# A change to a kernel

A Trainium2 kernel in Tile for eight cores. Each change is traced through the code before it is run; then its result is given, and at the end why.

## The inputs

From the reference program:

~~~python
kernel_name = 'mk_prb_d1_jaxref_r8_2a11e2'
_drawn_inputs = setup_float32
def setup_float32(seed: int=0):
    np.random.seed(seed)
    _w = jnp.asarray
    def _L0_attn_setup():
        import jax, jax.numpy as jnp
        import numpy as np
        NUM_HEADS = 16
        def _rope_tables(seq_len, head_dim, dtype):
            pos = jnp.arange(seq_len, dtype=jnp.float32)
            inv = jnp.power(10000.0, -2.0 * jnp.arange(head_dim // 2, dtype=jnp.float32) / head_dim)
            ang = pos[:, None] * inv[None, :]
            cos = jnp.repeat(jnp.cos(ang), 2, axis=-1).astype(dtype)
            sin = jnp.repeat(jnp.sin(ang), 2, axis=-1).astype(dtype)
            return (cos[None, None], sin[None, None])
        def _rotate_half_interleaved(x):
            x2 = jnp.stack([-x[..., 1::2], x[..., ::2]], axis=-1)
            return x2.reshape(x.shape)
        key = jax.random.key(0)
        k0, k1, k2, k3 = jax.random.split(key, 4)
        B, N, C = (2, 256, 128)
        s = 1.0 / np.sqrt(C)
        return {'x': jax.random.normal(k0, (B, N, C), dtype=jnp.float32), 'Wq': jax.random.normal(k1, (C, C), dtype=jnp.float32) * s, 'Wk': jax.random.normal(k2, (C, C), dtype=jnp.float32) * s, 'Wv': jax.random.normal(k3, (C, C), dtype=jnp.float32) * s}
    _L0_attn_in = _L0_attn_setup()
    def _L0_ffn_setup():
        import jax, jax.numpy as jnp
        import numpy as np
        B, S, E, H, NE, TOP_K = (4, 256, 128, 256, 8, 2)
        key = jax.random.key(0)
        ks = jax.random.split(key, 5)
        s = 0.02
        return {'x': jax.random.normal(ks[0], (B, S, E), jnp.float32), 'w1': jax.random.normal(ks[1], (NE, E, H), jnp.float32) * s, 'b1': jnp.zeros((NE, H), jnp.float32), 'w2': jax.random.normal(ks[2], (NE, H, H), jnp.float32) * s, 'b2': jnp.zeros((NE, H), jnp.float32), 'w3': jax.random.normal(ks[3], (NE, H, E), jnp.float32) * s, 'b3': jnp.zeros((NE, E), jnp.float32), 'gate_w': jax.random.normal(ks[4], (E, NE), jnp.float32) * s, 'gate_b': jnp.zeros((NE,), jnp.float32)}
    _L0_ffn_in = _L0_ffn_setup()
    _d = {'L0_attn_x': _L0_attn_in['x'], 'L0_attn_Wq': _L0_attn_in['Wq'], 'L0_attn_Wk': _L0_attn_in['Wk'], 'L0_attn_Wv': _L0_attn_in['Wv'], 'L0_ffn_w1': _L0_ffn_in['w1'], 'L0_ffn_b1': _L0_ffn_in['b1'], 'L0_ffn_w2': _L0_ffn_in['w2'], 'L0_ffn_b2': _L0_ffn_in['b2'], 'L0_ffn_w3': _L0_ffn_in['w3'], 'L0_ffn_b3': _L0_ffn_in['b3'], 'L0_ffn_gate_w': _L0_ffn_in['gate_w'], 'L0_ffn_gate_b': _L0_ffn_in['gate_b']}
    _x0 = _d['L0_attn_x']
    _d['L0_attn_x'] = jax.random.normal(jax.random.fold_in(jax.random.key(0), 1), (4, 1024, 128), dtype=_x0.dtype)
    del _x0
    return _d
def setup_float32(seed=0):
    import zlib
    import numpy as np
    out = dict(_drawn_inputs(seed))
    spreads = {'L0_ffn_b1': (0.0, 0.8),
     'L0_ffn_b2': (0.0, 0.8),
     'L0_ffn_b3': (0.0, 0.333),
     'L0_ffn_gate_b': (0.0, 0.47)}
    factors = {'L0_ffn_w1': 8.0, 'L0_ffn_w2': 8.0, 'L0_ffn_w3': 8.0, 'L0_ffn_gate_w': 2.893}
    for name, (base, spread) in spreads.items():
        noise = np.random.default_rng([zlib.crc32(name.encode()), seed]).standard_normal(out[name].shape)
        drawn = base * np.exp(spread * noise) if base else spread * noise
        out[name] = jnp.asarray(drawn.astype(out[name].dtype))
    for name, factor in factors.items():
        out[name] = (out[name] * factor).astype(out[name].dtype)
    return out
def setup_inputs():
    return {k: jnp.asarray(v).astype(jnp.bfloat16) for k, v in setup_float32(0).items()}
~~~

## The kernel

This version passes the check below.

~~~python
import contextlib
import numpy as np
import ml_dtypes
from concourse import mybir
import concourse.bass as bass
ACTF = mybir.ActivationFunctionType
ALU = mybir.AluOpType
AX = mybir.AxisListType
F32 = mybir.dt.float32
BF = mybir.dt.bfloat16
XA = (("core_a", "core_b"), None, None)
NH, D, C, NE, HID = 16, 8, 128, 8, 256
BS, NB = 64, 24
NS = BS * NB
HS = NS // 2
I32 = mybir.dt.int32
I16 = mybir.dt.int16
def input_shard_spec():
    return {"L0_attn_x": XA}
def _consts():
    bf = ml_dtypes.bfloat16
    inv = np.power(10000.0, -2.0 * np.arange(4, dtype=np.float32) / 8).astype(np.float32)
    freq = inv[(np.arange(128) % 8) // 2]
    tab = np.zeros((128, 2, 2, 512), np.float32)
    col = np.arange(512)
    tok = (col % 128) * 4 + col // 128
    for h in range(2):
        ang = ((h * 512 + tok).astype(np.float32)[None, :] * freq[:, None]).astype(np.float32)
        tab[:, 0, h] = np.cos(ang)
        tab[:, 1, h] = np.sin(ang)
    ident = np.eye(128, dtype=np.float32)
    mask = np.zeros((128, 4), np.float32)
    mask[np.arange(128), (np.arange(128) % 32) // 8] = 1.0
    cb = np.zeros((128, 272), np.float32)
    cb[:, 0:128] = ident
    cb[:, 128:256] = np.arange(128)[:, None] < np.arange(128)[None, :]
    e = np.arange(8)
    cb[0:8, 256:264] = BS * (e[:, None] < e[None, :])
    cb[0:8, 264:272] = e[:, None] <= e[None, :]
    return tab.astype(bf), cb.astype(bf), mask
def kernel(tc, ins, outs):
    with contextlib.ExitStack() as ctx:
        _body(ctx, tc, ins, outs)
def _body(ctx, tc, ins, outs):
    nc = tc.nc
    tab_np, idb_np, mask_np = _consts()
    tab_d = nc.inline_tensor(tab_np, name="rope_tab")
    idb_d = nc.inline_tensor(idb_np, name="ident_bf")
    mask_d = nc.inline_tensor(mask_np, name="mask_f32")
    x = ins["L0_attn_x"]
    out = outs[0]
    wp = ctx.enter_context(tc.sbuf_pool(name="w", bufs=1))
    sp = ctx.enter_context(tc.sbuf_pool(name="s", bufs=2))
    every = wp.tile([128, 8, 512], BF, name="every")
    fin = wp.tile([128, 4, C], BF, name="fin")
    with contextlib.ExitStack() as c2:
        c2.enter_context(tc.manual_schedule())
        _compute(c2, tc, ins, x, wp, sp, fin, tab_d, idb_d, mask_d)
    with tc.collective(replica_groups=[list(range(8))], shared_outs=[every[:]], sems=1) as cc:
        (recv,) = cc.sems
        cc.remote_dma_broadcast_einops(every[:], fin[:].rearrange("p i c -> p (i c)"), remote_sem=recv, repeat="R p f -> S p R f")
        cc.wait_inc(recv, 16, acquire=[every[:]])
    nc.sync.dma_start(out=out[:, :, :].rearrange("b (h p i) c -> p (b h) (i c)", h=2, i=4), in_=every[:])
def _compute(ctx, tc, ins, x, wp, sp, fin, tab_d, idb_d, mask_d):
    nc = tc.nc
    V, A, T, G = nc.vector, nc.scalar, nc.tensor, nc.gpsimd
    pp = ctx.enter_context(tc.psum_pool(name="ps", bufs=1))
    def mtile(shape, dt, name):
        return pp.tile(shape, dt, tag="M", bufs=1, name=name)
    def stile(name):
        return pp.tile([128, 3, 512], F32, tag="S", bufs=2, name=name)
    xin = wp.tile([128, 2, 4, C], BF, name="xin")
    wqkv = wp.tile([128, 3, C], BF, name="wqkv")
    cb = wp.tile([128, 272], BF, name="cb")
    idb, tri, tri8 = cb[:, 0:128], cb[:, 128:256], cb[0:8, 256:272]
    tab = wp.tile([128, 2, 2, 512], BF, name="tab")
    mask = wp.tile([128, 4], F32, name="mask")
    wall = wp.tile([128, NE, 1024], BF, name="wall")
    gw = wp.tile([128, NE], BF, name="gw")
    b12 = wp.tile([128, 2, HID], BF, name="b12")
    gb = wp.tile([128, NE], BF, name="gb")
    b3 = wp.tile([NE, C], BF, name="b3")
    nc.sync.dma_start(out=xin[:], in_=x[0, :, :].rearrange("(h p i) c -> p h i c", h=2, i=4))
    A.dma_start(out=wqkv[:, 0, :], in_=ins["L0_attn_Wq"][:, :])
    nc.sync.dma_start(out=wqkv[:, 1, :], in_=ins["L0_attn_Wk"][:, :])
    A.dma_start(out=cb[:], in_=idb_d[:, :])
    nc.sync.dma_start(out=tab[:], in_=tab_d[:, :, :, :])
    A.dma_start(out=wqkv[:, 2, :], in_=ins["L0_attn_Wv"][:, :])
    G.dma_start(out=mask[:], in_=mask_d[:, :])
    half_v = V.partition_id() % 2
    G.dma_start(out=gw[:], in_=ins["L0_ffn_gate_w"][:, :])
    V.memset(b12[:], 0.0)
    G.dma_start(out=b12[0:NE, 0, :], in_=ins["L0_ffn_b1"][:, :])
    G.dma_start(out=b12[0:NE, 1, :], in_=ins["L0_ffn_b2"][:, :])
    G.dma_start(out=gb[:], in_=ins["L0_ffn_gate_b"][None, :].to_broadcast([128, NE]))
    G.dma_start(out=b3[:], in_=ins["L0_ffn_b3"][:, :])
    nc.sync.dma_start(out=wall[:, :, 0:256], in_=ins["L0_ffn_w1"][:, :, :].rearrange("e c h -> c e h"))
    for k in range(2):
        nc.sync.dma_start(out=wall[:, :, 256 + k * 256:512 + k * 256], in_=ins["L0_ffn_w2"][:, k * 128:(k + 1) * 128, :].rearrange("e h m -> h e m"))
    for k in range(2):
        nc.sync.dma_start(out=wall[:, :, 768 + k * 128:896 + k * 128], in_=ins["L0_ffn_w3"][:, k * 128:(k + 1) * 128, :].rearrange("e h c -> h e c"))
    ones = wp.tile([128, 128], BF, name="ones")
    eps = wp.tile([128, 1], F32, name="eps")
    warm = wp.tile([128, 1], F32, name="warm")
    V.memset(eps[:], 1e-5)
    V.memset(warm[:], 1.0)
    V.memset(ones[:], 1.0)
    A.activation(warm[:], warm[:], ACTF.Sqrt)
    vaug = wp.tile([128, 8, NH, 32], BF, name="vaug")
    io8 = wp.tile([128, NE], F32, name="io8")
    V.memset(vaug[:].bitcast(mybir.dt.uint32), 0)
    G.memset(vaug[:, :, :, D:D + 1], 1.0)
    G.iota(io8[:], pattern=[[1, NE]], base=0, channel_multiplier=0, allow_small_or_imprecise_dtypes=True)
    ioS = wp.tile([128, NS], I16, name="ioS")
    G.iota(ioS[:], pattern=[[1, NS]], base=0, channel_multiplier=0, allow_small_or_imprecise_dtypes=True)
    ioB = wp.tile([1, NB], F32, name="ioB")
    G.iota(ioB[:], pattern=[[1, NB]], base=0, channel_multiplier=0, allow_small_or_imprecise_dtypes=True)
    xnT = wp.tile([128, 1024], BF, name="xnT")
    xo = [wp.tile([128, 4, C], BF, name=f"xo{h}") for h in range(2)]
    st = [wp.tile([128, 4, 6], F32, name=f"st{h}") for h in range(2)]
    mv = [wp.tile([128, 4, 2], F32, name=f"mv{h}") for h in range(2)]
    sd = [wp.tile([128, 4], F32, name=f"sd{h}") for h in range(2)]
    rs = [wp.tile([128, 4], F32, name=f"rs{h}") for h in range(2)]
    nm = [wp.tile([128, 4], F32, name=f"nm{h}") for h in range(2)]
    xn = [wp.tile([128, 4, C], BF, name=f"xn{h}") for h in range(2)]
    def ln_stats(h):
        V.tensor_copy(xo[h][:], xin[:, bass.ds(half_v if h == 0 else 1 - half_v, 1), :, :].rearrange("p o i c -> p (o i) c"))
        for i in range(4):
            V.bn_stats(out=st[h][:, i, :], in_=xo[h][:, i, :])
        for i in range(4):
            V.bn_aggr(out=mv[h][:, i, :], in_=st[h][:, i, :])
        A.activation(sd[h][:], mv[h][:, :, 1], ACTF.Sqrt, bias=eps[:])
    def ln_rstd(h):
        V.reciprocal(rs[h][:], sd[h][:])
        V.scalar_tensor_tensor(out=nm[h][:], in0=mv[h][:, :, 0], scalar=-1.0, in1=rs[h][:], op0=ALU.mult, op1=ALU.mult)
    def ln_apply(h, i, eng):
        if eng is A:
            A.activation(xn[h][:, i, :], xo[h][:, i, :], ACTF.Identity, scale=rs[h][:, i:i + 1], bias=nm[h][:, i:i + 1])
        else:
            eng.tensor_scalar(out=xn[h][:, i, :], in0=xo[h][:, i, :], scalar1=rs[h][:, i:i + 1], scalar2=nm[h][:, i:i + 1], op0=ALU.mult, op1=ALU.add)
    wps = mtile([128, 3, C], BF, "wps")
    for k in range(3):
        T.transpose(wps[:, k, :], wqkv[:, k, :], idb)
    wt = wp.tile([128, 3, C], BF, name="wt")
    wr = wp.tile([128, 2, C // 2, 2], BF, name="wr")
    ln_stats(0)
    A.activation(wt[:], wps[:], ACTF.Copy)
    wtp = wt[:, 0:2, :].rearrange("p k (j t) -> p k j t", t=2)
    G.tensor_scalar(out=wr[:, :, :, 0], in0=wtp[:, :, :, 1], scalar1=-1.0, scalar2=None, op0=ALU.mult)
    G.tensor_copy(wr[:, :, :, 1], wtp[:, :, :, 0])
    wrf = wr[:].rearrange("p k j t -> p k (j t)")
    ln_rstd(0)
    tp = pp.tile([128, 512], BF, tag="PV", name="tp")
    for i in range(4):
        ln_apply(0, i, V if i % 2 == 0 else A)
    for i in range(4):
        T.transpose(tp[:, i * 128:(i + 1) * 128], xn[0][:, i, :], idb)
    V.tensor_copy(xnT[:, 0:256], tp[:, 0:256])
    A.activation(xnT[:, 256:512], tp[:, 256:512], ACTF.Copy)
    ln_stats(1)
    A.activation(warm[:], warm[:], ACTF.Exp)
    qT = wp.tile([128, 512], BF, name="qT")
    kT = wp.tile([128, 1024], BF, name="kT")
    qm = wp.tile([128, 4, 512], BF, name="qm")
    def tabs(h, c0, n):
        return tab[:, :, bass.ds(half_v if h == 0 else 1 - half_v, 1), c0:c0 + n].rearrange("p a o t -> p (a o) t")
    def qmask(h, eng):
        eng.tensor_scalar(out=qm[:, h, :], in0=qT[:], scalar1=mask[:, h:h + 1], scalar2=None, op0=ALU.mult)
    su = [stile("su0"), stile("su1")]
    for k in range(2):
        for a, w in ((0, wt), (1, wrf)):
            T.matmul(su[k][:, a, :], lhsT=w[:, k, :], rhs=xnT[:, 0:512], start=True, stop=True)
    tpx = su[0][:, 2, :].bitcast(BF)
    for i in range(4):
        T.transpose(tpx[:, i * 128:(i + 1) * 128], xo[0][:, i, :], idb)
    xT = wp.tile([128, 512], BF, name="xT")
    A.activation(xT[:], tpx[:, 0:512], ACTF.Copy)
    rt = sp.tile([128, 2, 512], BF, name="rt")
    V.tensor_tensor(out=rt[:], in0=su[0][:, 0:2, :], in1=tabs(0, 0, 512), op=ALU.mult)
    V.tensor_tensor(out=qT[:], in0=rt[:, 0, :], in1=rt[:, 1, :], op=ALU.add)
    ln_rstd(1)
    for i in range(4):
        ln_apply(1, i, A)
    qmask(0, V)
    for c0 in (0, 256):
        rt = sp.tile([128, 2, 512], BF, name="rt")
        V.tensor_tensor(out=rt[:, :, 0:256], in0=su[1][:, 0:2, c0:c0 + 256], in1=tabs(0, c0, 256), op=ALU.mult)
        V.tensor_tensor(out=kT[:, c0:c0 + 256], in0=rt[:, 0, 0:256], in1=rt[:, 1, 0:256], op=ALU.add)
    for j in range(1, 4):
        qmask(j, G)
    vp = mtile([128, 4, C], F32, "vp")
    def vproj(q, vp):
        for t in range(4):
            kt = 4 * q + t
            T.matmul(vp[:, t, :], lhsT=xnT[:, kt * 128:(kt + 1) * 128], rhs=wt[:, 2, :], start=(t == 0), stop=(t == 3), skip_group_check=True)
    vproj(0, vp)
    gps = su[1][:, 2, 0:40].rearrange("p (i e) -> p i e", e=NE)
    for i in range(4):
        T.matmul(gps[:, i, :], lhsT=xT[:, i * 128:(i + 1) * 128], rhs=gw[:], start=(i == 0), stop=False, skip_group_check=True)
    T.matmul(gps[:, 4, :], lhsT=ones[:], rhs=gw[:], start=False, stop=True, skip_group_check=True)
    lgr = wp.tile([128, 5, NE], F32, name="lgr")
    A.activation(lgr[:], gps, ACTF.Copy)
    A.activation(vaug[:, 0:4, :, 0:D], vp[:].rearrange("p t (h d) -> p t h d", d=D), ACTF.Copy)
    slots = {}
    def at(n):
        def deco(f):
            slots.setdefault(n, []).append(f)
            return f
        return deco
    rk = wp.tile([128, 2, 512], BF, name="rk")
    @at(0)
    def _():
        tp = mtile([128, 512], BF, "tp1")
        for i in range(4):
            T.transpose(tp[:, i * 128:(i + 1) * 128], xn[1][:, i, :], idb)
        V.tensor_copy(xnT[:, 512:1024], tp[:])
    for a in range(2):
        @at(1 + a)
        def _(a=a):
            kp = mtile([128, 512], F32, "kp")
            T.matmul(kp[:], lhsT=(wt, wrf)[a][:, 1, :], rhs=xnT[:, 512:1024], start=True, stop=True)
            V.tensor_tensor(out=rk[:, a, :], in0=kp[:], in1=tabs(1, 0, 512)[:, a, :], op=ALU.mult)
            if a == 1:
                V.tensor_tensor(out=kT[:, 512:1024], in0=rk[:, 0, :], in1=rk[:, 1, :], op=ALU.add)
    @at(3)
    def _():
        vp = mtile([128, 4, C], F32, "vp1")
        vproj(1, vp)
        V.tensor_copy(vaug[:, 4:8, :, 0:D], vp[:].rearrange("p t (h d) -> p t h d", d=D))
    def bc(ap, n):
        return ap.rearrange("p (i o) -> p i o", o=1).to_broadcast([128, 4, n])
    def be(ap):
        return ap.rearrange("p (o e) -> p o e", o=1).to_broadcast([128, 4, NE])
    lg = wp.tile([128, 4, NE], F32, name="lg")
    gt = wp.tile([128, 4, NE], F32, name="gt")
    oh = wp.tile([128, 2, 4, NE], F32, name="oh")
    m8 = wp.tile([128, 4, 8], F32, name="m8")
    i8 = wp.tile([128, 4, 8], mybir.dt.uint32, name="i8")
    i8f = wp.tile([128, 4, 2], F32, name="i8f")
    gx = wp.tile([128, 4, NE + 2], F32, name="gx")
    mb = wp.tile([128, 4, NE], BF, name="mb")
    mpre = wp.tile([128, 5, NE], BF, name="mpre")
    @at(0)
    def _():
        V.tensor_tensor(out=gt[:], in0=be(lgr[:, 4, :]), in1=bc(mv[0][:, :, 0], NE), op=ALU.mult)
        V.tensor_tensor(out=gt[:], in0=lgr[:, 0:4, :], in1=gt[:], op=ALU.subtract)
        V.tensor_tensor(out=gt[:], in0=gt[:], in1=bc(rs[0][:], NE), op=ALU.mult)
        V.tensor_tensor(out=lg[:], in0=gt[:], in1=be(gb[:]), op=ALU.add)
    @at(1)
    def _():
        for i in range(4):
            V.max(out=m8[:, i, :], in_=lg[:, i, :])
        for i in range(4):
            V.max_index(out=i8[:, i, :], in_max=m8[:, i, :], in_values=lg[:, i, :])
        V.tensor_copy(i8f[:], i8[:, :, 0:2])
    @at(2)
    def _():
        for k in range(2):
            V.tensor_tensor(out=oh[:, k], in0=be(io8[:]), in1=i8f[:, :, k:k + 1].to_broadcast([128, 4, NE]), op=ALU.is_equal)
        V.tensor_tensor(out=mb[:], in0=oh[:, 0], in1=oh[:, 1], op=ALU.add)
        V.memset(mpre[:, 0, :], 0.0)
        for i in range(4):
            V.tensor_tensor(out=mpre[:, i + 1, :], in0=mpre[:, i, :], in1=mb[:, i, :], op=ALU.add)
    @at(4)
    def _():
        V.tensor_tensor(out=gx[:, :, 0:NE], in0=lg[:], in1=m8[:, :, 0:1].to_broadcast([128, 4, NE]), op=ALU.subtract)
        V.tensor_tensor(out=gx[:, :, NE:NE + 2], in0=m8[:, :, 0:2], in1=m8[:, :, 0:1].to_broadcast([128, 4, 2]), op=ALU.subtract)
    rk8 = wp.tile([128, 4, NE], F32, name="rk8")
    nbf = wp.tile([NE, 1], BF, name="nbf")
    nbb = wp.tile([NE, 128], BF, name="nbb")
    @at(4)
    def _():
        rp = mtile([128, 40], F32, "rp")
        T.matmul(rp[:, 0:32], lhsT=tri, rhs=mb[:].rearrange("p i e -> p (i e)"), start=True, stop=False, skip_group_check=True)
        T.matmul(rp[:, 0:32], lhsT=ones[:], rhs=mpre[:, 0:4, :].rearrange("p i e -> p (i e)"), start=False, stop=False, skip_group_check=True)
        T.matmul(rp[0:NE, 32:33], lhsT=mpre[:, 4, :], rhs=ones[:, 0:1], start=False, stop=True, skip_group_check=True)
        ni = wp.tile([NE, 1], I32, name="ni")
        V.tensor_scalar(out=ni[:], in0=rp[0:NE, 32:33], scalar1=float(BS - 1), scalar2=None, op0=ALU.add)
        V.tensor_scalar(out=ni[:], in0=ni[:], scalar1=6, scalar2=None, op0=ALU.logical_shift_right)
        V.tensor_copy(nbf[:], ni[:])
        V.tensor_copy(nbb[:], nbf[:].to_broadcast([NE, 128]))
        V.tensor_copy(rk8[:], rp[:, 0:32].rearrange("p (i e) -> p i e", e=NE))
    posf = wp.tile([128, 2, 4], F32, name="posf")
    posi = wp.tile([128, 2, 4], I32, name="posi")
    eoh = wp.tile([128, NS], BF, name="eoh")
    ebi = wp.tile([1, NB], I32, name="ebi")
    bcol = wp.tile([128, 2], F32, name="bcol")
    br = wp.tile([128, 16], F32, name="br")
    V.memset(bcol[:], 0.0)
    @at(5)
    def _():
        bp = mtile([128, 18], F32, "bp")
        T.matmul(bp[:, 0:16], lhsT=nbb[:], rhs=tri8, start=True, stop=False, skip_group_check=True)
        T.matmul(bp[0:NE, 16:17], lhsT=tri8[:, 0:NE], rhs=nbf[:], start=False, stop=False, skip_group_check=True)
        T.matmul(bp[0:NE, 17:18], lhsT=tri8[:, NE:16], rhs=nbf[:], start=False, stop=True, skip_group_check=True)
        V.tensor_copy(br[:], bp[:, 0:16])
        V.tensor_copy(bcol[0:NE, 0:1], bp[0:NE, 16:17])
        V.tensor_scalar(out=bcol[0:NE, 1:2], in0=bp[0:NE, 17:18], scalar1=float(BS), scalar2=None, op0=ALU.mult)
        eb = wp.tile([1, NB, NE], F32, name="eb")
        V.tensor_tensor(out=eb[:], in0=br[0:1, 8:16].rearrange("p (o e) -> p o e", o=1).to_broadcast([1, NB, NE]), in1=ioB[:].rearrange("p (b o) -> p b o", o=1).to_broadcast([1, NB, NE]), op=ALU.is_le)
        ebs = wp.tile([1, NB], F32, name="ebs")
        V.reduce_sum(out=ebs[:], in_=eb[:], axis=AX.X)
        V.tensor_scalar(out=ebi[:], in0=ebs[:], scalar1=float(NE - 1), scalar2=None, op0=ALU.min)
    wblk = wp.tile([128, NB, 1024], BF, name="wblk")
    @at(6)
    def _():
        V.tensor_tensor(out=rk8[:], in0=rk8[:], in1=be(br[:, 0:NE]), op=ALU.add)
        pk = wp.tile([128, 2, 4, NE], F32, name="pk")
        for k in range(2):
            V.tensor_tensor(out=pk[:, k], in0=oh[:, k], in1=rk8[:], op=ALU.mult)
        V.reduce_sum(out=posf[:], in_=pk[:], axis=AX.X)
        V.tensor_copy(posi[:], posf[:])
        for b0 in range(0, NB, 8):
            _, ev = nc.values_load_multi_w_load_instructions(ebi[0:1, b0:b0 + 8], engines=[mybir.EngineType.SP], min_val=0, max_val=NE - 1, skip_runtime_bounds_check_because="the expert index is a clamped count of at most NE - 1")
            for b in range(8):
                nc.sync.dma_start(out=wblk[:, b0 + b, :], in_=wall[:, bass.ds(ev[b], 1), :].rearrange("p o f -> p (o f)"))
        ef = wp.tile([128, NS], BF, name="ef")
        G.tensor_scalar(out=ef[:], in0=ioS[:], scalar1=bcol[:, 0:1], scalar2=None, op0=ALU.is_ge)
        el = wp.tile([128, NS], BF, name="el")
        G.tensor_scalar(out=el[:], in0=ioS[:], scalar1=bcol[:, 1:2], scalar2=None, op0=ALU.is_lt)
        G.tensor_tensor(out=eoh[:], in0=ef[:], in1=el[:], op=ALU.mult)
    xs = wp.tile([128, NS], BF, name="xs")
    for c in range(3):
        ohc = wp.tile([128, 4, 512], BF, name=f"ohc{c}")
        @at(12 + 4 * c)
        def _(c=c, ohc=ohc):
            xp = mtile([128, 512], F32, "xp")
            for i in range(4):
                T.matmul(xp[:], lhsT=xn[0][:, i, :], rhs=ohc[:, i, :], start=(i == 0), stop=(i == 3))
            V.tensor_copy(xs[:, c * 512:(c + 1) * 512], xp[:])
        for i in range(4):
            @at(7 + 4 * c + i)
            def _(c=c, i=i, ohc=ohc):
                it = ioS[:, c * 512:(c + 1) * 512]
                V.tensor_scalar(out=ohc[:, i, :], in0=it, scalar1=posf[:, 0, i:i + 1], scalar2=None, op0=ALU.is_equal)
                V.scalar_tensor_tensor(out=ohc[:, i, :], in0=it, scalar=posf[:, 1, i:i + 1], in1=ohc[:, i, :], op0=ALU.is_equal, op1=ALU.add)
    hid = {}
    def moe_mm(l, h):
        S = stile("hp")
        fl = S[:].rearrange("p b t -> p (b t)")
        bt = b12[:, l, :]
        for c0, c1 in ((0, 512), (512, 768), (768, 1024), (1024, 1536)):
            m, s0 = c0 // HS, c0 % HS
            T.matmul(fl[:, c0:c1], lhsT=bt[:, m * 128:(m + 1) * 128], rhs=eoh[:, h * HS + s0:h * HS + s0 + c1 - c0], start=(c0 % 512 == 0), stop=False, skip_group_check=True)
        for m in range(2):
            for bl in range(NB // 2):
                b = h * (NB // 2) + bl
                c0 = m * HS + bl * BS
                end = (c0 + BS) % 512 == 0
                if l == 0:
                    T.matmul(fl[:, c0:c0 + BS], lhsT=wblk[:, b, m * 128:(m + 1) * 128], rhs=xs[:, b * BS:(b + 1) * BS], start=False, stop=end, skip_group_check=True)
                else:
                    for k in range(2):
                        T.matmul(fl[:, c0:c0 + BS], lhsT=wblk[:, b, 256 + k * 256 + m * 128:384 + k * 256 + m * 128], rhs=hid[0, h][:, k, bl * BS:(bl + 1) * BS], start=False, stop=end and k == 1, skip_group_check=True)
        return S
    def moe_act(l, h, S):
        t = wp.tile([128, 2, HS], BF, name=f"hid{l}{h}")
        A.activation(t[:].rearrange("p k s -> p (k s)"), S[:].rearrange("p b t -> p (b t)"), ACTF.Gelu)
        hid[l, h] = t
    acc = wp.tile([128, 4, C], F32, name="acc")
    att = wp.tile([128, 4, C], F32, name="att")
    ysb = wp.tile([128, NS // 128, C], BF, name="ysb")
    yd = nc.dram_tensor("y_rows", [NS, C], BF)
    ysel = wp.tile([128, 2, 4, C], BF, name="ysel")
    gw2 = wp.tile([128, 4, 2], F32, name="gw2")
    done = []
    def j_of(t, j):
        return t[:].rearrange("p i (g j d) -> p i g j d", g=4, j=4)[:, :, :, j, :]
    def gate_weights():
        gs = wp.tile([128, 4], F32, name="gs")
        V.reduce_sum(out=gs[:], in_=gx[:, :, 0:NE], axis=AX.X)
        V.reciprocal(gs[:], gs[:])
        V.tensor_tensor(out=gw2[:], in0=gx[:, :, NE:NE + 2], in1=bc(gs[:], 2), op=ALU.mult)
    MOE_AT = 23
    for r in range(3):
        @at(MOE_AT + 2 + r)
        def l3(r=r):
            yp = mtile([128, 4, C], F32, "yp")
            for t in range(4):
                T.matmul(yp[:, t, :], lhsT=eoh[0:NE, (4 * r + t) * 128:(4 * r + t + 1) * 128], rhs=b3[:], start=(t == 0), stop=False, skip_group_check=True)
            for t in range(4):
                for u in range(2):
                    b = 2 * (4 * r + t) + u
                    h, bl = divmod(b, NB // 2)
                    for k in range(2):
                        T.matmul(yp[u * 64:u * 64 + 64, t, :], lhsT=hid[1, h][:, k, bl * BS:(bl + 1) * BS], rhs=wblk[:, b, 768 + k * 128:896 + k * 128], start=False, stop=(t == 3 and k == 1), skip_group_check=True)
            V.tensor_copy(ysb[:, 4 * r:4 * r + 4, :], yp[:])
            if r == 2:
                nc.sync.dma_start(out=yd[:, :].rearrange("(t p) c -> p t c", p=128), in_=ysb[:])
                for i in range(4):
                    for k in range(2):
                        G.indirect_dma_start(out=ysel[:, k, i, :], out_offset=None, in_=yd[:, :], in_offset=bass.IndirectOffsetOnAxis(ap=posi[:, k, i:i + 1], axis=0))
    @at(MOE_AT + 17)
    def combine():
        for i in range(4):
            V.scalar_tensor_tensor(out=acc[:, i, :], in0=ysel[:, 0, i, :], scalar=gw2[:, i, 0:1], in1=xo[0][:, i, :], op0=ALU.mult, op1=ALU.add)
            V.scalar_tensor_tensor(out=acc[:, i, :], in0=ysel[:, 1, i, :], scalar=gw2[:, i, 1:2], in1=acc[:, i, :], op0=ALU.mult, op1=ALU.add)
        for j in list(done):
            V.tensor_tensor(out=j_of(fin, j), in0=j_of(att, j), in1=j_of(acc, j), op=ALU.add)
        done.append("all")
    blocks = [(j, kt, g) for j in range(4) for kt in range(8) for g in range(4)]
    groups = [blocks[i:i + 3] for i in range(0, len(blocks), 3)]
    pv, ots, todo, late = {}, {}, [], []
    def do_pv(final=False):
        first = True
        while todo:
            n, (j, kt, g), pt = todo[0]
            if j not in pv:
                if not first and not final:
                    return
                pv[j] = pp.tile([128, 512], F32, tag="PV", name="pv")
            first = False
            todo.pop(0)
            T.matmul(pv[j][32 * g:32 * g + 32, :], lhsT=vaug[:, kt, 4 * g + j, :], rhs=pt[:, n, :], start=(kt == 0), stop=(kt == 7))
            if kt == 7 and g == 3:
                ot = sp.tile([128, 512], BF, name="ot")
                V.tensor_copy(ot[:], pv[j][:])
                late.append((j, ot))
    def finish(j, ot):
        op = mtile([128, 4, 4, 32], BF, "op")
        for i in range(4):
            T.transpose(op[:, i, :, :].rearrange("p g d -> p (g d)"), ot[:, i * 128:(i + 1) * 128], idb)
        rc = sp.tile([128, 4, 4], F32, name="rc")
        V.reciprocal(rc[:], op[:, :, :, D])
        tm = sp.tile([128, 4, 4, D], F32, name="tm")
        dst = tm[:] if "all" in done else j_of(att, j)
        V.tensor_tensor(out=dst, in0=op[:, :, :, 0:D], in1=rc[:].rearrange("p i (g o) -> p i g o", o=1).to_broadcast([128, 4, 4, D]), op=ALU.mult)
        if "all" in done:
            V.tensor_tensor(out=j_of(fin, j), in0=tm[:], in1=j_of(acc, j), op=ALU.add)
        else:
            done.append(j)
    units = groups[:MOE_AT] + [(0, 0), (0, 1), (1, 0), (1, 1)] + groups[MOE_AT:]
    sps = {}
    def do_s(n):
        if n >= len(units):
            return
        if len(units[n]) == 2 and units[n][0] in (0, 1):
            sps[n] = moe_mm(*units[n])
            return
        sps[n] = stile("sps")
        for m, (j, kt, g) in enumerate(units[n]):
            T.matmul(sps[n][:, m, :], lhsT=kT[32 * g:32 * g + 32, kt * 128:(kt + 1) * 128], rhs=qm[32 * g:32 * g + 32, j, :], start=True, stop=True)
    do_s(0)
    do_s(1)
    for n, grp in enumerate(units):
        is_moe = len(grp) == 2 and grp[0] in (0, 1)
        fl = list(late)
        if is_moe:
            if n == MOE_AT:
                A.activation(gx[:], gx[:], ACTF.Exp)
                gate_weights()
            moe_act(*grp, sps[n])
        else:
            pt = sp.tile([128, 3, 512], BF, name="pt", bufs=4)
            L = len(grp)
            A.activation(pt[:, 0:L, :], sps[n][:, 0:L, :], ACTF.Exp, scale=D ** -0.5)
            todo.extend((m, b, pt) for m, b in enumerate(grp))
        do_s(n + 2)
        do_pv()
        for a in fl:
            late.remove(a)
            finish(*a)
        for f in slots.pop(n, []):
            f()
    do_pv(True)
    assert not slots, sorted(slots)
    for a in late:
        finish(*a)
~~~

## The check

Each version is built for the chip and then run in the instruction-level simulator with its race detector on. The run must end, and the outputs must be finite and agree with the reference within bounds. A version can fail by a data race, a semaphore race, a deadlock, NaN or inf, wrong values, a read of memory that it has not written, or a refusal by the build. The simulator fills memory that was never written with NaN and refuses most reads of bytes that still belong to an earlier tile. Tile gives a tile its slot at its first write; tiles of one tag take their slots in the order in which the code first writes them, while other ready work may be reordered; a deadlock over slots is found when the kernel is built.

## Change 1, to the kernel above

~~~diff
--- before.py
+++ after.py
@@ -31,12 +31,15 @@
     ident = np.eye(128, dtype=np.float32)
     mask = np.zeros((128, 4), np.float32)
     mask[np.arange(128), (np.arange(128) % 32) // 8] = 1.0
-    cb = np.zeros((128, 272), np.float32)
+    cb = np.zeros((128, 272 + 256), np.float32)
     cb[:, 0:128] = ident
     cb[:, 128:256] = np.arange(128)[:, None] < np.arange(128)[None, :]
     e = np.arange(8)
     cb[0:8, 256:264] = BS * (e[:, None] < e[None, :])
     cb[0:8, 264:272] = e[:, None] <= e[None, :]
+    for g in range(4):
+        cb[0:8, 272 + 32 * g:280 + 32 * g] = BS * (e[:, None] < e[None, :])
+        cb[0:8, 400 + 32 * g:408 + 32 * g] = BS * (e[:, None] <= e[None, :])
     return tab.astype(bf), cb.astype(bf), mask
 def kernel(tc, ins, outs):
     with contextlib.ExitStack() as ctx:
@@ -71,7 +74,7 @@
         return pp.tile([128, 3, 512], F32, tag="S", bufs=2, name=name)
     xin = wp.tile([128, 2, 4, C], BF, name="xin")
     wqkv = wp.tile([128, 3, C], BF, name="wqkv")
-    cb = wp.tile([128, 272], BF, name="cb")
+    cb = wp.tile([128, 528], BF, name="cb")
     idb, tri, tri8 = cb[:, 0:128], cb[:, 128:256], cb[0:8, 256:272]
     tab = wp.tile([128, 2, 2, 512], BF, name="tab")
     mask = wp.tile([128, 4], F32, name="mask")
@@ -81,17 +84,19 @@
     gb = wp.tile([128, NE], BF, name="gb")
     b3 = wp.tile([NE, C], BF, name="b3")
     nc.sync.dma_start(out=xin[:], in_=x[0, :, :].rearrange("(h p i) c -> p h i c", h=2, i=4))
-    A.dma_start(out=wqkv[:, 0, :], in_=ins["L0_attn_Wq"][:, :])
+    half_a = A.partition_id() % 2
+    nc.sync.dma_start(out=wqkv[:, 0, :], in_=ins["L0_attn_Wq"][:, :])
     nc.sync.dma_start(out=wqkv[:, 1, :], in_=ins["L0_attn_Wk"][:, :])
-    A.dma_start(out=cb[:], in_=idb_d[:, :])
+    nc.sync.dma_start(out=cb[:], in_=idb_d[:, :])
     nc.sync.dma_start(out=tab[:], in_=tab_d[:, :, :, :])
-    A.dma_start(out=wqkv[:, 2, :], in_=ins["L0_attn_Wv"][:, :])
+    nc.sync.dma_start(out=wqkv[:, 2, :], in_=ins["L0_attn_Wv"][:, :])
     G.dma_start(out=mask[:], in_=mask_d[:, :])
     half_v = V.partition_id() % 2
     G.dma_start(out=gw[:], in_=ins["L0_ffn_gate_w"][:, :])
     V.memset(b12[:], 0.0)
-    G.dma_start(out=b12[0:NE, 0, :], in_=ins["L0_ffn_b1"][:, :])
-    G.dma_start(out=b12[0:NE, 1, :], in_=ins["L0_ffn_b2"][:, :])
+    for g in range(4):
+        nc.sync.dma_start(out=b12[32 * g:32 * g + NE, 0, :], in_=ins["L0_ffn_b1"][:, :])
+        nc.sync.dma_start(out=b12[32 * g:32 * g + NE, 1, :], in_=ins["L0_ffn_b2"][:, :])
     G.dma_start(out=gb[:], in_=ins["L0_ffn_gate_b"][None, :].to_broadcast([128, NE]))
     G.dma_start(out=b3[:], in_=ins["L0_ffn_b3"][:, :])
     nc.sync.dma_start(out=wall[:, :, 0:256], in_=ins["L0_ffn_w1"][:, :, :].rearrange("e c h -> c e h"))
@@ -123,10 +128,13 @@
     rs = [wp.tile([128, 4], F32, name=f"rs{h}") for h in range(2)]
     nm = [wp.tile([128, 4], F32, name=f"nm{h}") for h in range(2)]
     xn = [wp.tile([128, 4, C], BF, name=f"xn{h}") for h in range(2)]
+    def half(h, v):
+        return xin[:, bass.ds(v if h == 0 else 1 - v, 1), :, :].rearrange("p o i c -> p (o i) c")
     def ln_stats(h):
-        V.tensor_copy(xo[h][:], xin[:, bass.ds(half_v if h == 0 else 1 - half_v, 1), :, :].rearrange("p o i c -> p (o i) c"))
-        for i in range(4):
-            V.bn_stats(out=st[h][:, i, :], in_=xo[h][:, i, :])
+        xh = half(h, half_v)
+        for i in range(4):
+            V.bn_stats(out=st[h][:, i, :], in_=xh[:, i, :])
+        A.activation(xo[h][:], half(h, half_a), ACTF.Copy)
         for i in range(4):
             V.bn_aggr(out=mv[h][:, i, :], in_=st[h][:, i, :])
         A.activation(sd[h][:], mv[h][:, :, 1], ACTF.Sqrt, bias=eps[:])
@@ -150,13 +158,14 @@
     G.tensor_copy(wr[:, :, :, 1], wtp[:, :, :, 0])
     wrf = wr[:].rearrange("p k j t -> p k (j t)")
     ln_rstd(0)
-    tp = pp.tile([128, 512], BF, tag="PV", name="tp")
+    tps = [pp.tile([128, 256], BF, tag="PV", name="tpa"), mtile([128, 256], BF, "tpb")]
     for i in range(4):
         ln_apply(0, i, V if i % 2 == 0 else A)
-    for i in range(4):
-        T.transpose(tp[:, i * 128:(i + 1) * 128], xn[0][:, i, :], idb)
-    V.tensor_copy(xnT[:, 0:256], tp[:, 0:256])
-    A.activation(xnT[:, 256:512], tp[:, 256:512], ACTF.Copy)
+    for i in (0, 2, 1, 3):
+        T.transpose(tps[i % 2][:, (i // 2) * 128:(i // 2 + 1) * 128], xn[0][:, i, :], idb)
+    xv = xnT[:, 0:512].rearrange("p (u v t) -> p v u t", u=2, v=2)
+    V.tensor_copy(xv[:, 0], tps[0][:].rearrange("p (u t) -> p u t", u=2))
+    A.activation(xv[:, 1], tps[1][:].rearrange("p (u t) -> p u t", u=2), ACTF.Copy)
     ln_stats(1)
     A.activation(warm[:], warm[:], ACTF.Exp)
     qT = wp.tile([128, 512], BF, name="qT")
@@ -170,36 +179,41 @@
     for k in range(2):
         for a, w in ((0, wt), (1, wrf)):
             T.matmul(su[k][:, a, :], lhsT=w[:, k, :], rhs=xnT[:, 0:512], start=True, stop=True)
-    tpx = su[0][:, 2, :].bitcast(BF)
+    tpx = pp.tile([128, 512], BF, tag="PV", name="tpx")
     for i in range(4):
         T.transpose(tpx[:, i * 128:(i + 1) * 128], xo[0][:, i, :], idb)
     xT = wp.tile([128, 512], BF, name="xT")
-    A.activation(xT[:], tpx[:, 0:512], ACTF.Copy)
+    A.activation(xT[:], tpx[:], ACTF.Copy)
+    def krope(c0, c1):
+        rt = sp.tile([128, 2, 512], BF, name="rtk")
+        n = c1 - c0
+        V.tensor_tensor(out=rt[:, :, 0:n], in0=su[1][:, 0:2, c0:c1], in1=tabs(0, c0, n), op=ALU.mult)
+        return lambda: V.tensor_tensor(out=kT[:, c0:c1], in0=rt[:, 0, 0:n], in1=rt[:, 1, 0:n], op=ALU.add)
     rt = sp.tile([128, 2, 512], BF, name="rt")
     V.tensor_tensor(out=rt[:], in0=su[0][:, 0:2, :], in1=tabs(0, 0, 512), op=ALU.mult)
+    kadd = krope(0, 128)
     V.tensor_tensor(out=qT[:], in0=rt[:, 0, :], in1=rt[:, 1, :], op=ALU.add)
+    kadd()
+    qmask(0, V)
+    kadd = krope(128, 512)
     ln_rstd(1)
+    kadd()
     for i in range(4):
-        ln_apply(1, i, A)
-    qmask(0, V)
-    for c0 in (0, 256):
-        rt = sp.tile([128, 2, 512], BF, name="rt")
-        V.tensor_tensor(out=rt[:, :, 0:256], in0=su[1][:, 0:2, c0:c0 + 256], in1=tabs(0, c0, 256), op=ALU.mult)
-        V.tensor_tensor(out=kT[:, c0:c0 + 256], in0=rt[:, 0, 0:256], in1=rt[:, 1, 0:256], op=ALU.add)
+        ln_apply(1, i, V if i % 2 == 0 else A)
     for j in range(1, 4):
         qmask(j, G)
+    gps = mtile([128, 5, NE], F32, "gps")
+    for i in range(4):
+        T.matmul(gps[:, i, :], lhsT=xT[:, i * 128:(i + 1) * 128], rhs=gw[:], start=(i == 0), stop=False, skip_group_check=True)
+    T.matmul(gps[:, 4, :], lhsT=ones[:], rhs=gw[:], start=False, stop=True, skip_group_check=True)
+    lgr = wp.tile([128, 5, NE], F32, name="lgr")
+    A.activation(lgr[:], gps[:], ACTF.Copy)
     vp = mtile([128, 4, C], F32, "vp")
     def vproj(q, vp):
         for t in range(4):
             kt = 4 * q + t
             T.matmul(vp[:, t, :], lhsT=xnT[:, kt * 128:(kt + 1) * 128], rhs=wt[:, 2, :], start=(t == 0), stop=(t == 3), skip_group_check=True)
     vproj(0, vp)
-    gps = su[1][:, 2, 0:40].rearrange("p (i e) -> p i e", e=NE)
-    for i in range(4):
-        T.matmul(gps[:, i, :], lhsT=xT[:, i * 128:(i + 1) * 128], rhs=gw[:], start=(i == 0), stop=False, skip_group_check=True)
-    T.matmul(gps[:, 4, :], lhsT=ones[:], rhs=gw[:], start=False, stop=True, skip_group_check=True)
-    lgr = wp.tile([128, 5, NE], F32, name="lgr")
-    A.activation(lgr[:], gps, ACTF.Copy)
     A.activation(vaug[:, 0:4, :, 0:D], vp[:].rearrange("p t (h d) -> p t h d", d=D), ACTF.Copy)
     slots = {}
     def at(n):
@@ -208,21 +222,21 @@
             return f
         return deco
     rk = wp.tile([128, 2, 512], BF, name="rk")
-    @at(0)
+    @at(-1)
     def _():
         tp = mtile([128, 512], BF, "tp1")
         for i in range(4):
             T.transpose(tp[:, i * 128:(i + 1) * 128], xn[1][:, i, :], idb)
         V.tensor_copy(xnT[:, 512:1024], tp[:])
     for a in range(2):
-        @at(1 + a)
+        @at(a)
         def _(a=a):
             kp = mtile([128, 512], F32, "kp")
             T.matmul(kp[:], lhsT=(wt, wrf)[a][:, 1, :], rhs=xnT[:, 512:1024], start=True, stop=True)
             V.tensor_tensor(out=rk[:, a, :], in0=kp[:], in1=tabs(1, 0, 512)[:, a, :], op=ALU.mult)
             if a == 1:
                 V.tensor_tensor(out=kT[:, 512:1024], in0=rk[:, 0, :], in1=rk[:, 1, :], op=ALU.add)
-    @at(3)
+    @at(2)
     def _():
         vp = mtile([128, 4, C], F32, "vp1")
         vproj(1, vp)
@@ -286,16 +300,14 @@
     ebi = wp.tile([1, NB], I32, name="ebi")
     bcol = wp.tile([128, 2], F32, name="bcol")
     br = wp.tile([128, 16], F32, name="br")
-    V.memset(bcol[:], 0.0)
     @at(5)
     def _():
         bp = mtile([128, 18], F32, "bp")
         T.matmul(bp[:, 0:16], lhsT=nbb[:], rhs=tri8, start=True, stop=False, skip_group_check=True)
-        T.matmul(bp[0:NE, 16:17], lhsT=tri8[:, 0:NE], rhs=nbf[:], start=False, stop=False, skip_group_check=True)
-        T.matmul(bp[0:NE, 17:18], lhsT=tri8[:, NE:16], rhs=nbf[:], start=False, stop=True, skip_group_check=True)
+        T.matmul(bp[:, 16:17], lhsT=cb[0:8, 272:400], rhs=nbf[:], start=False, stop=False, skip_group_check=True)
+        T.matmul(bp[:, 17:18], lhsT=cb[0:8, 400:528], rhs=nbf[:], start=False, stop=True, skip_group_check=True)
         V.tensor_copy(br[:], bp[:, 0:16])
-        V.tensor_copy(bcol[0:NE, 0:1], bp[0:NE, 16:17])
-        V.tensor_scalar(out=bcol[0:NE, 1:2], in0=bp[0:NE, 17:18], scalar1=float(BS), scalar2=None, op0=ALU.mult)
+        V.tensor_copy(bcol[:], bp[:, 16:18])
         eb = wp.tile([1, NB, NE], F32, name="eb")
         V.tensor_tensor(out=eb[:], in0=br[0:1, 8:16].rearrange("p (o e) -> p o e", o=1).to_broadcast([1, NB, NE]), in1=ioB[:].rearrange("p (b o) -> p b o", o=1).to_broadcast([1, NB, NE]), op=ALU.is_le)
         ebs = wp.tile([1, NB], F32, name="ebs")
@@ -322,12 +334,15 @@
     xs = wp.tile([128, NS], BF, name="xs")
     for c in range(3):
         ohc = wp.tile([128, 4, 512], BF, name=f"ohc{c}")
-        @at(12 + 4 * c)
-        def _(c=c, ohc=ohc):
-            xp = mtile([128, 512], F32, "xp")
-            for i in range(4):
-                T.matmul(xp[:], lhsT=xn[0][:, i, :], rhs=ohc[:, i, :], start=(i == 0), stop=(i == 3))
-            V.tensor_copy(xs[:, c * 512:(c + 1) * 512], xp[:])
+        box = []
+        for i in range(4):
+            @at(9 + 4 * c + i)
+            def _(c=c, i=i, ohc=ohc, box=box):
+                if i == 0:
+                    box.append(mtile([128, 512], F32, "xp"))
+                T.matmul(box[0][:], lhsT=xn[0][:, i, :], rhs=ohc[:, i, :], start=(i == 0), stop=(i == 3))
+                if i == 3:
+                    V.tensor_copy(xs[:, c * 512:(c + 1) * 512], box[0][:])
         for i in range(4):
             @at(7 + 4 * c + i)
             def _(c=c, i=i, ohc=ohc):
@@ -339,9 +354,10 @@
         S = stile("hp")
         fl = S[:].rearrange("p b t -> p (b t)")
         bt = b12[:, l, :]
-        for c0, c1 in ((0, 512), (512, 768), (768, 1024), (1024, 1536)):
+        for g, (c0, c1) in enumerate(((0, 512), (1024, 1536), (512, 768), (768, 1024))):
             m, s0 = c0 // HS, c0 % HS
-            T.matmul(fl[:, c0:c1], lhsT=bt[:, m * 128:(m + 1) * 128], rhs=eoh[:, h * HS + s0:h * HS + s0 + c1 - c0], start=(c0 % 512 == 0), stop=False, skip_group_check=True)
+            r = slice(32 * min(g, 2), 32 * min(g, 2) + 32)
+            T.matmul(fl[:, c0:c1], lhsT=bt[r, m * 128:(m + 1) * 128], rhs=eoh[r, h * HS + s0:h * HS + s0 + c1 - c0], start=(c0 % 512 == 0), stop=False, skip_group_check=True)
         for m in range(2):
             for bl in range(NB // 2):
                 b = h * (NB // 2) + bl
@@ -355,7 +371,9 @@
         return S
     def moe_act(l, h, S):
         t = wp.tile([128, 2, HS], BF, name=f"hid{l}{h}")
-        A.activation(t[:].rearrange("p k s -> p (k s)"), S[:].rearrange("p b t -> p (b t)"), ACTF.Gelu)
+        fl = S[:].rearrange("p b t -> p (b t)")
+        for k in range(2):
+            A.activation(t[:, k, :], fl[:, k * HS:(k + 1) * HS], ACTF.Gelu)
         hid[l, h] = t
     acc = wp.tile([128, 4, C], F32, name="acc")
     att = wp.tile([128, 4, C], F32, name="att")
@@ -442,9 +460,11 @@
             T.matmul(sps[n][:, m, :], lhsT=kT[32 * g:32 * g + 32, kt * 128:(kt + 1) * 128], rhs=qm[32 * g:32 * g + 32, j, :], start=True, stop=True)
     do_s(0)
     do_s(1)
+    for f in slots.pop(-1):
+        f()
     for n, grp in enumerate(units):
         is_moe = len(grp) == 2 and grp[0] in (0, 1)
-        fl = list(late)
+        fl = list(late) if n > 20 else []
         if is_moe:
             if n == MOE_AT:
                 A.activation(gx[:], gx[:], ACTF.Exp)
~~~

### Trace

1. Hunks in order.
- `_consts`: `cb` widens to 528 columns. For g=0..3, columns 272+32g..+8 hold 64·(k<e) and 400+32g..+8 hold 64·(k<=e).
- SBUF tile `cb` becomes [128, 528].
- The A-queue DMAs move to sync, and `half_a` is added. The `b12` loads become eight sync DMAs at partitions 32g..32g+7.
- `ln_stats`: bn_stats reads `xin` directly, and A writes `xo`.
- `tp` is split into `tpa` (tag PV) and `tpb` (tag M).
- `tpx` moves to tag PV and `gps` to tag M. K rope becomes `krope` on columns 0:128 and 128:512. `ln_apply(1)` is split between V and A.
- Slots 0, 1, 2, 3 of the K/V second half move to -1, 0, 1, 2.
- `bcol` is written on all 128 rows and its memset is removed.
- `xp` is held over four slots per c.
- `moe_mm` bias uses 32-row tiles, and Gelu is split in two.
- The slot -1 pop is added, and `fl` stays empty until n > 20.

2. Constants and `cb`. The last written column is 400+96+8 = 504, below 528. `idb_d` is built from the same array, so the DMA shapes agree. `tri8` still covers 256:272.

3. Does `bcol` keep its meaning and cover every row? `T.matmul(bp[:, 16:17], lhsT=cb[0:8, 272:400], rhs=nbf[:], ...)` has K=8, M=128. Row 32g+e gets 64·sum of nb over k<e; other rows get 0. Column 17 likewise gets the inclusive sum, with BS already folded in. The first `bp` matmul has `start=True` with M=128, so bits of the bank are clear in all four quadrants and columns 16 and 17 are overwritten. `V.tensor_copy(bcol[:], bp[:, 16:18])` writes every row the memset used to cover. Zero rows give `is_ge 0` = 1 and `is_lt 0` = 0, hence `eoh` = 0. Nothing is left unwritten.

4. Bias tiles. `b12` is memset whole before the eight DMAs, so rows 8..31 of each group are zero. The list runs: g=0 columns 0:512 (bank 0, rows 0:32), g=1 1024:1536 (bank 2, rows 32:64), g=2 512:768 (bank 1, rows 64:96), g=3 768:1024 (bank 1, rows 64:96 through `min(g, 2)`). For c0=1024, m=1 and s0=256, so eoh columns run to h·768+768: inside. Starts fall on 0, 1024 and 512; 768 follows 512 with the bits clear, so it overwrites.

5. Can two row tiles write one bank at once? The Trainium skill's PSUM page says different row tiles must not access one bank together. Here row tiles 0, 1 and 2 own banks 0, 2 and 1, and the two bank 1 writes share a row tile. The block matmuls that follow have K=128, so they occupy every row group, including whichever one the earlier write still uses. That closes the conflict.

6. `ln_stats`. `xh[:, i, :]` indexes a register-offset AP on V with `half_v`; the copy on A uses `half_a`, so each engine reads its own register value. `half` yields [128,4,C], matching `xo[h][:]`. The copy is bf16 to bf16, so values stay. Readers of `xo` (the `tpx` transposes and `combine`) come later, through tracked tiles.

7. Split `tp`. i=0,2 go to `tpa` halves 0 and 1; i=1,3 to `tpb`. `xv` views (u v t) with i=2u+v, so `xv[:, 0]` receives i=0,2 and `xv[:, 1]` i=1,3. All 512 columns are written. V and A read different banks.

8. Banks: S is 2×3, M is 1, PV is 1, total 8. M order at setup: `wps` (released by the A copy to `wt`), `tpb` (released by the A copy to `xnT`), `gps` (released by `lgr`), `vp` (released by the `vaug` copy), `tp1`. Each reader is written before the next tile's first write. PV: `tpa` read by V, then `tpx` read by A into `xT`, then `pv`. Does A stall in a ring? A's sequence is xo0, sd0, wt, apply 1 and 3, xnT, xo1, sd1, warm, xT, apply(1), lgr, vaug. sd1 needs V's bn_aggr, which precedes V's rope. `xT` needs T's transposes, which need `xo[0]` and the release of `tpa`. No edge returns.

9. `krope`: two allocations with 2 KiB per slot. Even if they share the `rt` tag with the q tile, the third first write comes after the add that ends the first tile's reads. `kadd` closes over its own `rt` and n (128, then 384), and covers 0:512. With roughly 187 KB summed against about 212,800 bytes usable, SBUF has ample room.

10. Shifted slots. `slots.pop(-1)` runs after `do_s(0)`, `do_s(1)`, whose blocks reach kt=1, j=0: kT 0:256, written. `tp1` then fills xnT 512:1024. kp runs at n=0 and 1, so kT is complete at n=1; block 16 (kt=4) is in group 5, issued by `do_s(5)` at n=3. `vaug` 4:8 is written at n=2, before the PV of group 5.

11. Does holding `xp` jam tag M? c=0 holds slots 9..12, c=1 13..16, c=2 17..20, each ended by the V copy at i=3. Other M tiles from slots are at -1..5 and 25..27. `finish` also takes M: j=0 ends in group 10, so it formerly ran at n=11, inside the hold. `fl = list(late) if n > 20 else []` moves it to n=21. j=1 ends with block 63, group 21, and finishes at n=22. Two `ot` slots hold both. This guard is exactly what prevents the slot cycle.

12. `ohc[:, i]` is written at 7+4c+i and read at 9+4c+i. For c=2, i=3: 18 and 20. `xs` finishes at n=20; `do_s(23)`, the first `moe_mm`, is issued at n=21. `box`, `i` and `c` are bound as defaults, and start/stop stay on i=0 and 3. Intervening matmuls write S and PV banks, so no `first_mm` clears the M bank mid-sum.

13. Gelu halves: `fl[:, k * HS:(k + 1) * HS]` is m=k, matching `hid[...][:, k, ...]`. Both reads are on A after T has finished the tile.

14. Weighing: no fault was found. The riskiest new access is the `xp` accumulation held in the single M slot through slots 9 to 20, closed by the `n > 20` guard; next come the row-tiled bias writes, closed by distinct banks per row tile. The forecast is a pass.

Verdict before the run: it passes the check (chance of passing: 88 in 100).

### Result

The version passed the check.

## Why change 1 passed

A near version deadlocked:

~~~text
concourse.bass_interp.DeadlockException: Deadlock detected!
Tile op_578 (needed by I-579, InstMatmult from kernel.py::440) is waiting for a slot of tag 'M' of pool 'ps' (bufs=1); all of that tag's slots are held by xp_550.
If the tiles on a line above must be live at the same time, raise bufs= for their tag or give some of them another tag.
Core 0, ins I-580, InstMatmult from kernel.py::440 deadlocked waiting for instruction I-579, InstMatmult from kernel.py::440 to start in instruction I-580
Core 0, ins I-581, InstMatmult from kernel.py::440 deadlocked waiting for instruction I-579, InstMatmult from kernel.py::440 to start in instruction I-581
[cut]
~~~

From that version to this one:

~~~diff
--- before.py
+++ after.py
@@ -357,5 +357,5 @@
         for g, (c0, c1) in enumerate(((0, 512), (1024, 1536), (512, 768), (768, 1024))):
             m, s0 = c0 // HS, c0 % HS
-            r = slice(32 * g, 32 * g + 32)
+            r = slice(32 * min(g, 2), 32 * min(g, 2) + 32)
             T.matmul(fl[:, c0:c1], lhsT=bt[r, m * 128:(m + 1) * 128], rhs=eoh[r, h * HS + s0:h * HS + s0 + c1 - c0], start=(c0 % 512 == 0), stop=False, skip_group_check=True)
         for m in range(2):
@@ -465,5 +465,5 @@
     for n, grp in enumerate(units):
         is_moe = len(grp) == 2 and grp[0] in (0, 1)
-        fl = list(late)
+        fl = list(late) if n > 20 else []
         if is_moe:
             if n == MOE_AT:
~~~

The place most likely to break is tag M, which has `bufs=1`. The change opens `xp` at slot `9 + 4 * c` and frees it only by the V copy at i == 3, so c=0, 1, 2 hold the bank over n=9..12, 13..16 and 17..20.

`finish` also takes an M tile, `op`. Head group j=0 ends with block 31, in group 10. Its `ot` joins `late` at n=10, after `fl` was taken, so with `fl = list(late)` the finish runs at n=11, before that trip's slots.

There `op` needs the bank that `xp` holds, while the remaining `xp` matmuls (i=2 and i=3) stand behind the `op` transposes on TensorE. The copy that would free the bank therefore never becomes ready. The message names this pair: `op_578` waits for tag 'M', held by `xp_550`. That this is c=0 at n=11 follows from the code.

`fl = list(late) if n > 20 else []` moves the first finish to n=21, after the last copy at n=20. j=1 ends in group 21 and finishes at n=22, so the two `ot` slots suffice. The other line that differs, `r = slice(...)`, only picks the rows of the bias matmuls and takes no tile, so it has no part in this deadlock; it ends a separate hazard that the message does not report, g=2 and g=3 writing bank 1 from different row tiles. The rule comes from the message and the code: a tile gets its slot only after the holder is released.

The trace in hindsight. The forecast was right. Step 11 decided it: it placed the `xp` holds at 9..12, 13..16 and 17..20, found that j=0 would otherwise finish at n=11, inside a hold, and closed this with the `n > 20` line. The near version's message confirms that cycle. Recounted: block 31 lies in group 10, block 63 in group 21, and the last `xp` copy is at n=20. Step 6's list of the readers of `xo` leaves out `ln_apply`, which also reads it later. The pass settles, for the simulator, step 8's doubt about tag order and step 12's about an accumulation spread over four slots. It settles nothing about the chip (not run).

To carry over. When an accumulation is stretched over several loop trips in a tag with `bufs=1`, list every other user of that tag inside the span, including deferred work such as `finish`, and check that none is issued before the copy that frees the slot.
